# A change to a kernel

A Trainium2 kernel in raw Bass. Each change is traced through the code before it is run; then its result is given, and at the end why.

## The inputs

From the reference program:

~~~python
kernel_name = 'mk_seq_preln_d4_jaxref_r8_a78c78'
~~~

The reference program's inputs, by name, type and shape:

~~~text
L0_attn_x: float32 [16, 256, 128]
L0_attn_Wq: float32 [128, 1024]
L0_attn_Wk: float32 [128, 1024]
L0_attn_Wv: float32 [128, 1024]
L0_attn_Wg: float32 [128, 1024]
L0_attn_Wo: float32 [1024, 128]
L0_attn_w1: float32 [128, 342]
L0_attn_w2: float32 [128, 342]
L0_attn_w3: float32 [342, 128]
L0_attn_g_attn: float32 [128]
L0_attn_g_ffn: float32 [128]
L0_ffn_weight: float32 [128, 128]
L0_ffn_bias: float32 [128]
L1_attn_Wq: float32 [128, 128]
L1_attn_bq: float32 [128]
L1_attn_Wk: float32 [128, 128]
L1_attn_bk: float32 [128]
L1_attn_Wv: float32 [128, 128]
L1_attn_bv: float32 [128]
L1_attn_Wo: float32 [128, 128]
L1_attn_bo: float32 [128]
L1_ffn_wg: float32 [128, 8]
L1_ffn_w1: float32 [8, 128, 512]
L1_ffn_b1: float32 [8, 512]
L1_ffn_w2: float32 [8, 512, 128]
L1_ffn_b2: float32 [8, 128]
L2_attn_Wq: float32 [128, 128]
L2_attn_Wk: float32 [128, 128]
L2_attn_Wv: float32 [128, 128]
L2_attn_Wo: float32 [128, 128]
L2_ffn_ln1_g: float32 [128]
L2_ffn_ln1_b: float32 [128]
L2_ffn_w1: float32 [512, 128]
L2_ffn_b1: float32 [512]
L2_ffn_ln2_g: float32 [512]
L2_ffn_ln2_b: float32 [512]
L2_ffn_w2: float32 [128, 512]
L2_ffn_b2: float32 [128]
L3_attn_ln_gamma: float32 [128]
L3_attn_ln_beta: float32 [128]
L3_attn_W_in: float32 [128, 512]
L3_attn_b_in: float32 [512]
L3_attn_conv_w: float32 [4, 256]
L3_attn_conv_b: float32 [256]
L3_attn_W_x: float32 [256, 96]
L3_attn_W_dt: float32 [64, 256]
L3_attn_b_dt: float32 [256]
L3_attn_A_log: float32 [256, 16]
L3_attn_D: float32 [256]
L3_attn_W_out: float32 [256, 128]
L3_attn_b_out: float32 [128]
L3_ffn_router_w: float32 [128, 8]
L3_ffn_router_b: float32 [8]
L3_ffn_w1: float32 [8, 128, 512]
L3_ffn_b1: float32 [8, 512]
L3_ffn_w2: float32 [8, 512, 128]
L3_ffn_b2: float32 [8, 128]
L3_ffn_ln_g: float32 [128]
L3_ffn_ln_b: float32 [128]
~~~

## The kernel

This version passes the check below. Parts that the changes do not touch are left out, as marked.

~~~python
from contextlib import ExitStack
import concourse.bass as bass
import numpy as np
from concourse import mybir
F32 = mybir.dt.float32
BF16 = mybir.dt.bfloat16
I32 = mybir.dt.int32
ALU = mybir.AluOpType
ACT = mybir.ActivationFunctionType
AXX = mybir.AxisListType.X
ds = bass.ds
P = 128
SEQ = 256
NSEQ = 16
# ... lines 15 to 20 left out
def wait_apart(eng, g, sem, value):
    eng.wait_ge(sem, value)
    g.waits = (g.waits + 1) % 64
    scrap = g.scrap[:, g.waits:g.waits + 1]
    if eng is g.pool:
        eng.tensor_tensor(scrap, g.ones[:, 0:1], g.ones[:, 0:1], ALU.mult)
    else:
        eng.memset(scrap, 0.0)
# ... lines 29 to 44 left out
class Space:
    def __init__(self, nc, layer):
        self.nc, self.layer, self.ctx = nc, layer, ExitStack()
    def __call__(self, name, shape, dt=F32):
        return self.ctx.enter_context(self.nc.sbuf_tensor(f"{self.layer}_{name}", shape, dt))
    def close(self):
        self.ctx.close()
def constants():
# ... lines 53 to 58 left out
    mid = np.where(same & (loc_t >= half) & (loc_u >= half) & (u <= t), 1.0, 0.0)
    mid -= np.where(same & (loc_t < half) & (loc_u < half) & (u > t), 1.0, 0.0)
    m64 = np.where((t >= blk) & (u >= blk) & (u <= t), 1.0, 0.0)
    m64 = m64 + np.where((t < blk) & (u < blk) & (u > t), 1.0, 0.0)
    after, upto = np.where(u > t, 1.0, 0.0), np.where(u <= t, 1.0, 0.0)
    c["gate_sums"] = np.stack([np.concatenate([mid, m64, after], 1), np.concatenate([mid, m64, upto], 1)], 1)
    seen = (t >= u).astype(np.int32)
    c["seen"] = np.concatenate([seen, seen], 1).astype(np.int32)
    c["head_ones"] = np.stack([(t < DK), (t >= DK)], 1)
    c["upto"] = upto
# ... lines 69 to 81 stand in the diff
    c["causal"] = np.concatenate([own, np.zeros((P, P)), own], 1)
    return {k: np.ascontiguousarray(v if v.dtype == np.int32 else v.astype(np.float32)) for k, v in c.items()}
def seq_cols(s):
    return ds(s * (2 * P), 2 * P)
def halves(ap):
    return ap.rearrange("p (a b) -> p a b", a=2)
def load(nc, g):
    g.loaded = nc.alloc_semaphore("loaded")
    sig = Signals(nc, "load")
    sb = Space(nc, "load")
# ... lines 92 to 95 left out
    with nc.Block() as block:
        @block.sync
        def _(sp):
            for dst, src in g.first:
                sp.dma_start(dst, src).then_inc(g.loaded, 16)
        @block.gpsimd
        def _(pool):
            pool.memset(g.ident[:, :], 0.0).then_inc(made, 1)
# ... lines 104 to 107 left out
            pool.affine_select(out=g.ident[:, :], in_=g.ident[:, :], compare_op=ALU.not_equal, fill=1.0,
                               base=0, pattern=[[-1, P]], channel_multiplier=1).then_inc(made, 1)
        @block.vector
        def _(dve):
            dve.wait_ge(g.loaded, 16 * len(g.first))
# ... lines 113 to 119 left out
class Norm:
    def __init__(self, g, sb, sig, eps2=None):
# ... lines 122 to 127 left out
    def vector(self, dve):
        g = self.g
        var = g.mv[:, :].rearrange("p (t k) -> p t k", k=2)[:, :, 1]
        dve.tensor_scalar(self.t[:, :], var, LN_EPS, None, ALU.add).then_inc(self.sum_ready, 1)
        dve.wait_ge(self.rs_ready, 1)
        if self.eps2 is None:
            return
        dve.tensor_tensor(self.t2[:, :], var, g.rs[:, :], ALU.mult).then_inc(self.sum2_ready, 1)
        dve.wait_ge(self.sum2_ready, 1)
        dve.tensor_tensor(self.t2[:, :], self.t2[:, :], g.rs[:, :], ALU.mult).then_inc(self.sum2_ready, 1)
        dve.wait_ge(self.sum2_ready, 2)
        dve.tensor_scalar(self.t2[:, :], self.t2[:, :], self.eps2, None, ALU.add).then_inc(self.sum2_ready, 1)
        dve.wait_ge(self.rs2_ready, 1)
        dve.tensor_tensor(g.rs12[:, :], g.rs2[:, :], g.rs[:, :], ALU.mult).then_inc(self.both_ready, 1)
        dve.wait_ge(self.both_ready, 1)
    def gpsimd(self, pool):
        g = self.g
        pool.wait_ge(self.sum_ready, 1)
        pool.tensor_tensor(g.rs[:, :], self.t[:, :], g.neg_half[:, 0:NTILE], ALU.pow).then_inc(self.rs_ready, 1)
# ... lines 147 to 154 left out
class Finish:
    def __init__(self, g, sb, sig, n=2):
        self.g = g
        self.st = [sb(f"fin_st{u}", [P, 2, 6]) for u in range(n)]
        self.mv = [sb(f"fin_mv{u}", [P, 4]) for u in range(n)]
        self.st_ready, self.mv_ready = sig("fin_st", n), sig("fin_mv", n)
    def vector(self, dve, u, i, s, x_ready):
        g = self.g
        wait_apart(dve, g, x_ready, i + 1)
        for h in range(2):
            ins = dve.bn_stats(self.st[u][:, h, :], g.x[:, ds(s * (2 * P) + h * P, P)])
        ins.then_inc(self.st_ready[u], 1)
        wait_apart(dve, g, self.st_ready[u], i + 1)
        for h in range(2):
            ins = dve.bn_aggr(self.mv[u][:, 2 * h:2 * h + 2], self.st[u][:, h, :])
        ins.then_inc(self.mv_ready[u], 1)
        dve.wait_ge(self.mv_ready[u], i + 1)
        dve.tensor_copy(g.mv[:, ds(s * 4, 4)], self.mv[u][:, :])
def gla(nc, g):
    sb, sig = Space(nc, "gla"), Signals(nc, "gla")
    pb = g.pb
    QK, EX, SC, OB, TB = pb[0:2], pb[2:4], pb[4:6], pb[6], pb[7]
# ... lines 177 to 186 left out
    qm = [sb(f"qm{k}", [P, 2, P]) for k in range(2)]
# ... lines 188 to 197 left out
    prep, zeroed, later_loaded = sig("prep"), sig("zeroed"), sig("loads")
    x0_ready, hn_ready, hT_psum, hT_ready = sig("x0"), sig("hn"), sig("hTp"), sig("hT")
    v_psum, v_ready, g_psum, gabs, gexp, gln, lna_ready = (
        sig("vp"), sig("v"), sig("gp"), sig("gabs"), sig("gexp"), sig("gln"), sig("lna"))
    qk_psum, sq_ready, ss_ready, ssc_ready, rn_ready, vs_ready = (
        sig("qk"), sig("sq"), sig("ss"), sig("ssc"), sig("rn"), sig("vs"))
    e_psum, ex_ready, qkx_ready = sig("ep"), sig("ex"), sig("qkx")
    s_psum, sc_ready, cr_ready, o_psum, on_ready, oT_psum, oT_ready = (
# ... lines 206 to 209 left out
    with nc.Block() as block:
# ... lines 211 to 216 left out
        def _(dve):
# ... lines 218 to 223 left out
            with dve.Fori(0, NSEQ) as i:
# ... lines 225 to 239 left out
                for step in range(HP + 2):
                    if step < HP:
                        k = step % 2
                        dve.wait_ge(ex_ready, at(i, step))
                        q, kk = halves(QK[k][:, 0:256]), halves(QK[k][:, 256:512])
# ... lines 245 to 433 left out
def swiglu(nc, g):
    sb, sig = Space(nc, "ffn"), Signals(nc, "ffn")
    U = range(2)
# ... lines 437 to 445 left out
    fin = Finish(g, sb, sig)
# ... lines 447 to 449 left out
    hT_psum, hT_ready, ab_psum, e_ready, e1_ready, sig_ready, as_ready, m_ready, o_psum, z_ready, x_ready = (
        sig("hTp", 2), sig("hT", 2), sig("abp", 2), sig("e", 2), sig("e1", 2), sig("sg", 2), sig("as", 2),
        sig("m", 2), sig("op", 2), sig("z", 2), sig("x", 2))
    A = [g.pb[4 * u] for u in U]
    B = [g.pb[4 * u + 1] for u in U]
# ... lines 455 to 555 left out
    def __init__(self, eng, sems, i, per, items=(0, 1)):
        self.eng, self.sems, self.i, self.per, self.n, self.items = eng, sems, i, per, 0, items
    def step(self, f, apart=None):
# ... lines 559 to 568 left out
def normalised(dve, g, out, s, scale):
    for h in range(2):
        ins = dve.tensor_scalar(out[:, h, :], g.x[:, ds(s * (2 * P) + h * P, P)], mean_of(g, s * 2 + h),
                                scale_of(scale, s * 2 + h), ALU.subtract, ALU.mult)
    return ins
# ... lines 574 to 609 left out
    sb, sig = Space(nc, "mx"), Signals(nc, "mx")
    U = range(2)
    norm = Norm(g, sb, sig)
    fin = Finish(g, sb, sig)
    xn = [sb(f"xn{u}", [P, 2, P]) for u in U]
# ... lines 615 to 620 left out
    xT = [sb(f"xT{u}", [P, SEQ]) for u in U]
    wT = sb("wT", [P, P])
    wq_steps, wT_psum, wT_ready = sig("wq"), sig("wTp"), sig("wT")
    steps, xd_ready, xT_psum, xT_ready, o_psum, x_ready = (
        sig("steps", 2), sig("xd", 2), sig("xTp", 2), sig("xT", 2), sig("op", 2), sig("x", 2))
# ... lines 626 to 680 left out
    sb, sig = Space(nc, "ca"), Signals(nc, "ca")
    U = range(2)
    norm = Norm(g, sb, sig)
    fin = Finish(g, sb, sig)
    QS = float(P) ** -0.5
    bqs = sb("bqs", [P, 1])
    xn = [sb(f"xn{u}", [P, 2, P]) for u in U]
    xT = [sb(f"xT{u}", [P, SEQ]) for u in U]
# ... lines 689 to 692 left out
    mx = [sb(f"mx{u}", [P, 2]) for u in U]
    sums = [sb(f"sums{u}", [P, 2]) for u in U]
    rinv = [sb(f"rinv{u}", [P, 2]) for u in U]
    pT = [sb(f"pT{u}", [P, 3 * P]) for u in U]
    cT = [sb(f"cT{u}", [P, SEQ]) for u in U]
# ... lines 698 to 702 left out
     p_ready, rinv_ready, pT_psum, pT_ready, c_psum, cT_ready, o_psum, z_ready, x_ready) = [sig(n, 2) for n in names]
    B = [[g.pb[4 * u + j] for j in range(4)] for u in U]
# ... lines 705 to 814 left out
E_N, HID = 8, 512
HC = HID // P
GT = 4
# ... lines 818 to 821 left out
    sb, sig = Space(nc, name), Signals(nc, name)
    U = range(2)
    norm = Norm(g, sb, sig)
    xn = [sb(f"xn{u}", [P, 2, P]) for u in U]
    xT = [sb(f"xT{u}", [P, SEQ]) for u in U]
    lg = sb("lg", [P, NTILE * E_N])
    xn_ready, xT_psum, xT_ready, kept, lg_psum, lg_ready = (
        sig("xn", 2), sig("xTp", 2), sig("xT", 2), sig("kept", 2), sig("lgp", 2), sig("lg", 2))
# ... lines 830 to 834 left out
    done, exp_ready, oh_ready, cum_psum, cum_ready = sig("done"), sig("exp"), sig("oh"), sig("cump"), sig("cum")
# ... lines 836 to 997 left out
def experts(nc, g, name, w1, b1, w2, b2, last):
    sb, sig = Space(nc, name), Signals(nc, name)
    GW = GT * P
    xg = [sb(f"xg{k}", [P, GW]) for k in range(2)]
    cg = sb("cg", [P, GT * E_N])
    cT = sb("cT", [E_N, GW])
# ... lines 1004 to 1006 left out
    rs, ve = sb("rs", [P, GT]), sb("ve", [P, GT])
    func = ACT.Gelu if last else ACT.Relu
    xg_ready, cg_ready, cT_psum, cT_ready, b_psum, acc_ready = (
# ... lines 1010 to 1012 left out
    y_psum, sum_ready, x_ready, st_ready, mv_ready, ve_ready, rs_ready, ln_ready = (
# ... lines 1014 to 1017 left out
    with nc.Block() as block:
# ... lines 1019 to 1040 left out
        def _(pe):
            with pe.Fori(0, NGROUP) as i:
                pe.wait_ge(xg_ready, i + 1)
                for e in range(E_N + 1):
# ... lines 1045 to 1056 left out
                    if e == 1:
                        pe.wait_ge(cT_ready, i + 1)
# ... lines 1059 to 1075 left out
        def _(dve):
            with dve.Fori(0, NGROUP) as i:
# ... lines 1078 to 1104 left out
                if not last:
                    dve.tensor_copy(g.mv[:, ds(i * (GT * 2), GT * 2)], mv[:, :, :].rearrange("p t k -> p (t k)"))
                    dve.tensor_copy(g.x[:, cols], flat).then_inc(x_ready, 1)
                    dve.wait_ge(x_ready, i + 1)
# ... lines 1109 to 1131 left out
    experts(nc, g, "e1", g.e1_w1, g.e1_b1, g.e1_w2, g.e1_b2, False)
def router3(nc, g):
    router(nc, g, "r3", g.r3_w, g.r3_b, True)
# ... lines 1135 to 1332 stand in the diff
    sb, sig = Space(nc, "tm"), Signals(nc, "tm")
    U = range(2)
    norm = Norm(g, sb, sig, eps2=1e-5)
    fin = Finish(g, sb, sig)
    C4 = HID // P
    W2 = P + 1
    part = sb("part", [P, 2])
    scale = sb("scale", [P, 2])
# ... lines 1341 to 1347 left out
    xn = [sb(f"xn{u}", [P, 2, P]) for u in U]
    xT = [sb(f"xT{u}", [P, SEQ]) for u in U]
# ... lines 1350 to 1358 left out
     z_ready, z2_ready, x_ready) = [sig(n, 2) for n in names]
    B = [[g.pb[4 * u + j] for j in range(4)] for u in U]
    with nc.Block() as block:
        @block.vector
        def _(dve):
# ... lines 1364 to 1386 left out
            dve.tensor_copy(scale[:, :], unit[:, :]).then_inc(w_ready, 1)
# ... lines 1388 to 1391 left out
            with dve.Fori(0, NSEQ // 2) as i:
                for u in U:
                    normalised(dve, g, xn[u], i * 2 + u, g.rs12).then_inc(xn_ready[u], 1)
                for u in U:
                    dve.wait_ge(o_psum[u], i + 1)
# ... lines 1397 to 1401 left out
                    dve.scalar_tensor_tensor(out=m2[u][:, :], in0=o[:, :, P + 1], scalar=1.0 / HID, in1=m2[u][:, :],
                                             op0=ALU.mult, op1=ALU.subtract).then_inc(m2_ready[u], 1)
# ... lines 1404 to 1482 left out
DI, NS, DR = 256, 16, 64
ND = DI // P
SG = 2
NG = NS // SG
def mamba(nc, g):
    sb, sig = Space(nc, "mb"), Signals(nc, "mb")
    norm = Norm(g, sb, sig, eps2=1e-5)
    st, mv = sb("st", [P, 2, 6]), sb("mv", [P, 4])
    R = range(2)
    win = sb("win", [P, 2 * DI])
    bin_ = sb("bin", [P, 4])
    A = sb("A", [P, ND, NS])
    x0 = [sb(f"x0{k}", [P, 2, P]) for k in R]
    xn = sb("xn", [P, 2, P])
    xT = sb("xT", [P, SEQ])
    up = sb("up", [P, ND, SEQ + 3])
    cv = sb("cv", [P, ND, SEQ])
    rs = sb("rs", [P, ND, SEQ])
# ... lines 1501 to 1504 left out
    bc32, part = sb("bc32", [P, SEQ]), sb("part", [P, SEQ], BF16)
    bc = [sb(f"bc{k}", [P, SEQ], BF16) for k in R]
    sel = sb("sel", [P, 2 * NS], BF16)
# ... lines 1508 to 1524 left out
     rest_ready, mid_ready, bc_ready) = \
        [sig(n) for n in names]
    RING, YB = g.pb[0:4], g.pb[4]
    TB, UB, RB = g.pb[5], g.pb[6], g.pb[7]
# ... lines 1529 to 1605 left out
    def pe_prepare(pe, s, k, stage):
        if stage == 0:
            pe.wait_ge(xn_ready, s + 1)
            for h in range(2):
                ins = pe.transpose(TB[:, h * P:(h + 1) * P], xn[:, h, :], g.ident[:, :])
            ins.then_inc(xT_psum, 1)
        if stage == 1:
            pe.wait_ge(xT_ready, s + 1)
            for c in range(4):
                ins = pe.matmul((UB, RB)[c // 2][:, (c % 2) * 256:(c % 2 + 1) * 256], win[:, c * P:(c + 1) * P],
                                xT[:, :], start=True, stop=True)
            ins.then_inc(ur_psum, 1)
        if stage == 4:
            pe.wait_ge(uc_ready, s + 1)
            for j, w in enumerate((W_dx, W_bc)):
                for c in range(ND):
                    ins = pe.matmul(TB[:, j * 256:(j + 1) * 256], w[:, c, :], uc[k][:, c, :], start=(c == 0),
                                    stop=(c == ND - 1))
            ins.then_inc(xd_psum, 1)
        if stage == 5:
            pe.wait_ge(xd_ready, s + 1)
            for c in range(ND):
                ins = pe.matmul(UB[:, c * 256:(c + 1) * 256], W_dt[:, c * P:(c + 1) * P], xd[:, :],
                                start=True, stop=True)
            ins.then_inc(d_psum, 1)
# ... lines 1631 to 1654 left out
    def dve_finish(dve, s, k):
        dve.wait_ge(y_psum, s * NS + NS)
        for c in range(ND):
            ins = dve.scalar_tensor_tensor(out=yy[:, c, :], in0=uc[k][:, c, :], scalar=g.m_D[:, c:c + 1],
                                           in1=YB[:, c * 256:(c + 1) * 256], op0=ALU.mult, op1=ALU.add)
        ins.then_inc(yy_ready, 1)
        dve.wait_ge(yy_ready, s * 2 + 1)
        dve.tensor_tensor(yy[:, :, :], yy[:, :, :], gr[k][:, :, :], ALU.mult).then_inc(yy_ready, 1)
# ... lines 1663 to 1678 left out
    def act_scan(act, s, k, grp):
        for c in range(ND):
            for j in range(SG):
                n = grp * SG + j
                ins = act.activation(dA[grp % 2][:, c, j, 1:SEQ], delta[k][:, c, 1:SEQ], ACT.Exp,
                                     scale=A[:, c, n:n + 1])
# ... lines 1685 to 1706 left out
    def turns(start, body, end):
        def run(eng):
            start(eng)
            body(eng, 0, 0, 1)
            with eng.Fori(0, NSEQ // 2 - 1) as i:
                body(eng, i * 2 + 1, 1, i * 2 + 2)
                body(eng, i * 2 + 2, 0, i * 2 + 3)
            body(eng, NSEQ - 1, 1, None)
            end(eng)
        return run
# ... lines 1717 to 1754 left out
    def pe_start(pe):
        for stage in range(STAGES):
            pe_prepare(pe, 0, 0, stage)
        pe.wait_ge(bc_ready, 1)
        for n in range(4):
            pe_broadcast(pe, 0, 0, n)
    def pe_body(pe, s, k, nxt):
        for grp in range(NG):
            if nxt is not None and grp == (NS - 4) // SG:
                pe.wait_ge(bc_ready, nxt + 1)
            for n in (grp * SG, grp * SG + 1):
                pe_sum(pe, s, k, n)
                if n + 4 < NS:
                    pe_broadcast(pe, s, k, n + 4)
                elif nxt is not None:
                    pe_broadcast(pe, nxt, 1 - k, n + 4 - NS)
            if nxt is not None and grp in PE_WHEN:
                pe_prepare(pe, nxt, 1 - k, PE_WHEN[grp])
        pe_out(pe, s, k)
    def nothing(eng):
        pass
    with nc.Block() as block:
# ... lines 1777 to 1800 left out
        def _(act):
            act.activation(A[:, :, :], g.A_log[:, :, :], ACT.Exp).then_inc(a_ready, 1)
# ... lines 1803 to 1816 left out
def store(nc, g, out):
    sig = Signals(nc, "store")
    stored = sig("stored")
    with nc.Block() as block:
        @block.sync
        def _(sp):
            sp.dma_start(out.rearrange("b (h p) d -> p (b h) d", p=P),
                         g.x[:, :].rearrange("p (t d) -> p t d", d=P)).then_inc(stored, 16)
            sp.wait_ge(stored, 16)
# ... lines 1826 to 1828 left out
def program(nc, ins, consts, out):
    g = Globals()
    ctx = ExitStack()
    with ctx:
        def sb(name, shape, dt=F32):
            return ctx.enter_context(nc.sbuf_tensor(name, shape, dt))
        g.pb = [ctx.enter_context(nc.psum_tensor(f"bank{b}", [P, 512], F32)) for b in range(8)]
        g.x = sb("x", [P, NTILE * P])
        g.mv = sb("mv", [P, NTILE * 2])
        g.rs, g.rs2, g.rs12 = sb("rs", [P, NTILE]), sb("rs2", [P, NTILE]), sb("rs12", [P, NTILE])
        g.ident, g.neg_half, g.ones = sb("ident", [P, P]), sb("neg_half", [P, NTILE]), sb("ones", [P, P])
        g.scrap, g.waits, g.pool = sb("scrap", [P, 64]), 0, nc.gpsimd
        g.zeros, g.xT, g.coef = sb("zeros", [P, NTILE]), sb("xT_or_y", [P, NTILE * P]), sb("coef", [P, NTILE * E_N])
        g.y = g.xT
        g.loads = [(g.x[:, :].rearrange("p (t d) -> p t d", d=P),
                    ins["L0_attn_x"].rearrange("b (h p) d -> p (b h) d", p=P))]
        def weight(name, src, shape, dt=F32):
            t = sb(name, shape, dt)
            g.loads.append((t[tuple([slice(None)] * len(shape))], src))
            return t
        def whole(t):
            return t[tuple([slice(None)] * len(t.shape))]
# ... lines 1851 to 1854 left out
            return weight(name, v.rearrange("(a n) -> a n", a=1), [1, v.shape[0]])
        def const(name, dt=F32):
            return weight("c_" + name, consts[name], list(consts[name].shape), dt)
# ... lines 1858 to 1864 stand in the diff
        g.Wg = weight("Wg", ins["L0_attn_Wg"], [P, HEADS * DK])
        g.Wo = weight("Wo", ins["L0_attn_Wo"].rearrange("(c p) n -> p c n", p=P), [P, HP, P])
# ... lines 1867 to 1871 left out
        g.first, g.loads = g.loads, []
# ... lines 1873 to 1890 left out
        g.expert_loads = [(whole(g.e3_w1), ins["L3_ffn_w1"].rearrange("e p h -> p e h")),
                          (whole(g.e3_b1), ins["L3_ffn_b1"]),
# ... lines 1893 to 1900 stand in the diff
        g.l2_g1, g.l2_s1 = (weight("l2_" + n, ins["L2_ffn_ln1_" + n], [P, 1]) for n in "gb")
        g.l2_g2, g.l2_s2 = (weight("l2_2" + n, ins["L2_ffn_ln2_" + n], [P, HC]) for n in "gb")
# ... lines 1903 to 1919 left out
def laid_out(inputs):
    a = {k: np.asarray(v) for k, v in inputs.items()}
    def down(v):
        return v.reshape(-1, P).T
    for n in ("L1_ffn_b1", "L3_ffn_b1"):
        a[n] = a[n].reshape(E_N, HC, P).transpose(2, 0, 1)
# ... lines 1926 to 1935 stand in the diff
              "L3_attn_b_in", "L3_attn_conv_b", "L3_attn_b_dt", "L3_attn_D"):
        a[n] = down(a[n])
    a["L3_attn_conv_w"] = a["L3_attn_conv_w"].reshape(4, 2, P).transpose(2, 1, 0)
    return a
def kernel(**inputs):
# ... lines 1941 to 1943 left out
    arrays, ins, consts = {}, {}, {}
# ... lines 1945 to 1947 left out
        ins[name] = nc.dram_tensor(f"in_{name}", a.shape, mybir.dt.from_np(a.dtype), kind="ExternalInput").ap()
    for name, a in constants().items():
        arrays[f"const_{name}"] = a
        consts[name] = nc.dram_tensor(f"const_{name}", a.shape, mybir.dt.from_np(a.dtype), kind="ExternalInput").ap()
# ... lines 1952 to 1955 left out
~~~

## The check

Each version is built for the chip and then run in the instruction-level simulator with its race detector on. The run must end, and the outputs must be finite and agree with the reference within bounds. A version can fail by a data race, a semaphore race, a deadlock, NaN or inf, wrong values, a read of memory that it has not written, or a refusal by the build. The simulator fills memory that was never written with NaN and refuses most reads of bytes that still belong to an earlier tile.

## Change 1, to the kernel above

~~~diff
--- before.py
+++ after.py
@@ -69,13 +69,17 @@
     c["expert_order"] = np.broadcast_to(8.0 - np.arange(8), (P, 8))
     freq = np.exp(np.arange(0, 8, 2, dtype=np.float32) * np.float32(-np.log(10000.0) / 8))
     ang = (np.arange(SEQ, dtype=np.float32)[:, None] * freq).T
-    rope = np.zeros((4, 32, SEQ), np.float32)
-    rope[:, 0:8:2], rope[:, 1:8:2] = np.cos(ang), -np.sin(ang)
-    c["rope_q"] = rope.reshape(P, SEQ)
-    rope = rope.copy()
-    rope[:, 8] = 1.0
-    c["rope_k"] = rope.reshape(P, SEQ)
-    c["key_one"] = (t % 32 == 8).astype(np.float32).reshape(P, 1)
+    rope = np.zeros((P // 8, 8, SEQ), np.float32)
+    rope[:, 0::2], rope[:, 1::2] = np.cos(ang), -np.sin(ang)
+    c["rope"] = rope.reshape(P, SEQ)
+    rows = np.zeros((P, 2, 3, 2, 8, 8), np.float32)
+    for side, order in enumerate((Q_PARTS, K_PARTS)):
+        for prod, part in enumerate(order):
+            for r in range(P):
+                rows[r, side, part, r // 8 % 2, prod, r % 8] = 1.0
+    c["part_rows"] = rows.reshape(P, 6, P)
+    c["pair_rows"] = np.where(u // 16 == np.arange(8), 1.0, 0.0)
+    c["max_rows"] = np.where((u < 64) & (u % 32 < 24) & (u % 8 == np.arange(8)), 1.0, 0.0)
     c["part_sum"] = np.where((u < 96) & (u % 32 == np.arange(32)), 1.0, 0.0)
     c["part_signs"] = np.concatenate([np.where(u >= 32, -1.0, 0.0), np.where(u >= 64, -1.0, 0.0)], 1)
     own = np.where(t <= u, 0.0, -3e38)
@@ -1135,198 +1139,331 @@
 def experts3(nc, g):
     experts(nc, g, "e3", g.e3_w1, g.e3_b1, g.e3_w2, g.e3_b2, True)
 RH, HD = 16, 8
-RG = RH // 4
+RP = RH // 2
+Q_PARTS, K_PARTS = (0, 0, 1, 0, 2, 1), (0, 1, 0, 2, 0, 1)
 def rope_attention(nc, g):
     sb, sig = Space(nc, "ra"), Signals(nc, "ra")
-    U = range(2)
     norm = Norm(g, sb, sig)
-    fin = Finish(g, sb, sig)
+    fin = Finish(g, sb, sig, 1)
     SC = float(HD) ** -0.5
-    xn = [sb(f"xn{u}", [P, 2, P]) for u in U]
-    xT = [sb(f"xT{u}", [P, SEQ]) for u in U]
-    q = [sb(f"q{u}", [P, RG, SEQ]) for u in U]
-    k = [sb(f"k{u}", [P, RG, SEQ]) for u in U]
-    v = [sb(f"v{u}", [P, 2, RH, HD + 1]) for u in U]
-    mx = [sb(f"mx{u}", [P, RG, 2, 4, 32]) for u in U]
-    NPT = 4
-    pT = [[sb(f"pT{u}_{b}", [P, 512]) for b in range(NPT)] for u in U]
-    rinv = [sb(f"rinv{u}", [P, 2, RH]) for u in U]
-    cn = [sb(f"cn{u}", [P, 2, P]) for u in U]
-    cT = [sb(f"cT{u}", [P, SEQ]) for u in U]
-    zeroed, experts_loaded = sig("zeroed"), sig("loads")
-    names = ["xn", "xTp", "xT", "qkp", "q", "kk", "vp", "v", "mp", "mx", "mTp", "qm", "sp", "p", "cp", "rinv", "cn",
-             "cTp", "cT", "op", "x"]
-    (xn_ready, xT_psum, xT_ready, qk_psum, q_ready, k_ready, v_psum, v_ready, m_psum, mx_ready, mT_psum, qm_ready,
-     s_psum, p_ready, c_psum, rinv_ready, cn_ready, cT_psum, cT_ready, o_psum, x_ready) = [sig(n, 2) for n in names]
-    B = [[g.pb[4 * u + j] for j in range(4)] for u in U]
-    def pairs(bank):
-        return bank[:, :].rearrange("p (a t) -> p a t", a=2)
-    def scores_bank(u, h):
-        return B[u][1 + h % 3]
-    def ctx_of(u):
-        return B[u][0][:, 0:2 * RH * (HD + 1)].rearrange("p (a h d) -> p a h d", a=2, h=RH)
+    R = range(2)
+    base, sel = sb("base", [P, 6, P]), sb("sel", [P, 6, RP, P], BF16)
+    max_of, identb = sb("max_of", [P, RP], BF16), sb("identb", [P, P], BF16)
+    xn, xT = sb("xn", [P, 2, P]), sb("xT", [P, SEQ])
+    qk = sb("qk", [P, 2 * SEQ])
+    parts = [sb(f"part{j}", [P, 2 * SEQ], BF16) for j in range(3)]
+    kk = [sb(f"k{k}", [P, RP, SEQ], BF16) for k in R]
+    qz = [sb(f"q{k}", [P, RP, 2 * SEQ], BF16) for k in R]
+    v = [sb(f"v{k}", [P, 2, RH, 32]) for k in R]
+    mx, mrest = sb("mx", [P, 2, 2, RP]), sb("mrest", [P, 2, 2, RP])
+    mb = sb("mb", [P, 2, 2, 32], BF16)
+    neg = sb("neg", [P, 2 * SEQ], BF16)
+    pT = [sb(f"pT{b}", [P, 2 * SEQ]) for b in range(4)]
+    cs = sb("cs", [P, 4, SEQ])
+    rinv = sb("rinv", [P, 2, RH])
+    cn, cT = sb("cn", [P, 2, P]), sb("cT", [P, SEQ])
+    CT, SB, PR = g.pb[0:2], g.pb[2:4], g.pb[4:8]
+    loads, zeroed, built = sig("loads"), sig("zeroed"), sig("built")
+    names = ["xn", "xTp", "xT", "qkp", "vp", "v", "rope", "hi", "rest", "mid", "low", "kp", "qp", "kc", "qc", "mp",
+             "mx", "mh", "mr", "mm", "ml", "mTp", "neg", "sp", "p", "cp", "c0", "c1", "cTp", "rinv", "cn", "cnTp",
+             "cnT", "op", "x"]
+    (xn_ready, xT_psum, xT_ready, qk_psum, v_psum, v_ready, rope_ready, hi_ready, rest_ready, mid_ready, low_ready,
+     k_psum, q_psum, k_ready, q_ready, m_psum, mx_ready, mh_ready, mrest_ready, mm_ready, ml_ready, mT_psum,
+     neg_ready, s_psum, p_ready, c_psum, cs0_ready, cs1_ready, ct_psum, rinv_ready, cn_ready, cnT_psum, cnT_ready,
+     o_psum, x_ready) = [sig(n) for n in names]
+    def first(s):
+        return isinstance(s, int) and s == 0
+    def dve_prepare(dve, s, k, step):
+        if step == 0:
+            normalised(dve, g, xn, s, g.rs).then_inc(xn_ready, 1)
+        if step == 1:
+            dve.wait_ge(qk_psum, s + 1)
+            if not first(s):
+                dve.wait_ge(low_ready, s)
+            dve.tensor_tensor(halves(qk[:, :]), halves(PR[1][:, :]),
+                              g.rope[:, :].unsqueeze(1).broadcast_to([P, 2, SEQ]), ALU.mult).then_inc(rope_ready, 1)
+        if 2 <= step < 6:
+            b = step - 2
+            dve.wait_ge(k_psum, s * 4 + (b + 1))
+            dve.tensor_copy(kk[k][:, 2 * b:2 * b + 2, :], halves(PR[0][:, :])).then_inc(k_ready, 1)
+        if 3 <= step < 7:
+            for h in range(4 * (step - 3), 4 * (step - 3) + 4):
+                dve.wait_ge(m_psum, s * RH + (h + 1))
+                dve.tensor_reduce(mx[:, :, h % 2, h // 2], halves(PR[2 + h % 2][:, :]), AXX, ALU.max)\
+                    .then_inc(mx_ready, 1)
+        if step == 7:
+            dve.wait_ge(mx_ready, s * RH + RH)
+            dve.tensor_scalar(mb[:, :, :, 0:8], mx[:, :, :, :], -1.0, None, ALU.mult).then_inc(mh_ready, 1)
+            dve.wait_ge(mh_ready, s + 1)
+            for t in range(2):
+                ins = dve.scalar_tensor_tensor(out=mrest[:, t, :, :], in0=mx[:, t, :, :], scalar=-1.0,
+                                               in1=mb[:, t, :, 0:8], op0=ALU.mult, op1=ALU.subtract)
+            ins.then_inc(mrest_ready, 1)
+            dve.wait_ge(mrest_ready, s + 1)
+            dve.tensor_copy(mb[:, :, :, 8:16], mrest[:, :, :, :]).then_inc(mm_ready, 1)
+            dve.wait_ge(mm_ready, s + 1)
+            dve.tensor_tensor(mb[:, :, :, 16:24], mrest[:, :, :, :], mb[:, :, :, 8:16], ALU.subtract)\
+                .then_inc(ml_ready, 1)
+    def pool_prepare(pool, s):
+        pool.wait_ge(rope_ready, s + 1)
+        pool.tensor_copy(parts[0][:, :], qk[:, :]).then_inc(hi_ready, 1)
+        pool.wait_ge(hi_ready, s + 1)
+        pool.tensor_tensor(qk[:, :], qk[:, :], parts[0][:, :], ALU.subtract).then_inc(rest_ready, 1)
+        pool.wait_ge(rest_ready, s + 1)
+        pool.tensor_copy(parts[1][:, :], qk[:, :]).then_inc(mid_ready, 1)
+        pool.wait_ge(mid_ready, s + 1)
+        pool.tensor_tensor(parts[2][:, :], qk[:, :], parts[1][:, :], ALU.subtract).then_inc(low_ready, 1)
+    def act_prepare(act, s, k, step):
+        if step == 0:
+            act.wait_ge(xT_psum, s + 1)
+            act.activation(xT[:, :], PR[0][:, 0:256], ACT.Copy).then_inc(xT_ready, 1)
+        if step == 1:
+            act.wait_ge(v_psum, s + 1)
+            act.activation(v[k][:, :, :, 0:HD], PR[0][:, 256:512].rearrange("p (a h d) -> p a h d", a=2, h=RH),
+                           ACT.Copy).then_inc(v_ready, 1)
+        if 2 <= step < 6:
+            b = step - 2
+            act.wait_ge(q_psum, s * 4 + (b + 1))
+            for a in range(2):
+                rows = slice(64 * a, 64 * a + 64)
+                ins = act.activation(qz[k][rows, 2 * b:2 * b + 2, a * 256:(a + 1) * 256], halves(PR[1][rows, :]),
+                                     ACT.Copy)
+            ins.then_inc(q_ready, 1)
+        if step == 7:
+            act.wait_ge(mT_psum, s + 1)
+            for a in range(2):
+                ins = act.activation(neg[32 * a:32 * a + 32, a * 256:(a + 1) * 256],
+                                     PR[0][32 * a:32 * a + 32, 0:256], ACT.Copy)
+            ins.then_inc(neg_ready, 1)
+    def pe_maxima(pe, s, k, h):
+        if h >= 2:
+            pe.wait_ge(mx_ready, s * RH + (h - 1))
+        for t in range(2):
+            c = (h % 2) * 256 + t * P
+            ins = pe.matmul(PR[2 + h % 2][:, t * 256:(t + 1) * 256], qz[k][:, h // 2, c:c + P], kk[k][:, h // 2, :],
+                            start=True, stop=True)
+        ins.then_inc(m_psum, 1)
+    def pe_prepare(pe, s, k, step):
+        if step == 0:
+            pe.wait_ge(xn_ready, s + 1)
+            for h in range(2):
+                ins = pe.transpose(PR[0][:, h * P:(h + 1) * P], xn[:, h, :], g.ident[:, :])
+            ins.then_inc(xT_psum, 1)
+        if step == 1:
+            pe.wait_ge(xT_ready, s + 1)
+            for j, w in enumerate((g.l2_Wq, g.l2_Wk)):
+                ins = pe.matmul(PR[1][:, j * 256:(j + 1) * 256], w[:, :], xT[:, :], start=True, stop=True)
+            ins.then_inc(qk_psum, 1)
+            for h in range(2):
+                ins = pe.matmul(PR[0][:, 256 + h * P:256 + (h + 1) * P], xT[:, h * P:(h + 1) * P], g.l2_Wv[:, :],
+                                start=True, stop=True)
+            ins.then_inc(v_psum, 1)
+        if 2 <= step < 6:
+            b = step - 2
+            if b == 0:
+                pe.wait_ge(low_ready, s + 1)
+                pe.wait_ge(v_ready, s + 1)
+            for side, (bank, done, psum) in enumerate(((PR[1], q_ready, q_psum), (PR[0], k_ready, k_psum))):
+                if b:
+                    pe.wait_ge(done, s * 4 + b)
+                for c in range(2):
+                    for j in range(3):
+                        ins = pe.matmul(bank[:, c * 256:(c + 1) * 256], sel[:, 3 * side + j, 2 * b + c, :],
+                                        parts[j][:, side * 256:(side + 1) * 256], start=(j == 0), stop=(j == 2))
+                ins.then_inc(psum, 1)
+        if step == 7:
+            pe.wait_ge(ml_ready, s + 1)
+            for t in range(2):
+                ins = pe.matmul(PR[0][0:64, t * P:(t + 1) * P], mb[:, t, :, :].rearrange("p a r -> p (a r)"),
+                                identb[:, :], start=True, stop=True)
+            ins.then_inc(mT_psum, 1)
+    def pe_scores(pe, s, k, p):
+        if p == 0:
+            pe.wait_ge(neg_ready, s + 1)
+        for t in range(2):
+            if p or not first(s):
+                pe.wait_ge(p_ready, s * RH + (2 * p + t - 1))
+            pe.matmul(SB[t][:, :], kk[k][:, p, t * P:(t + 1) * P], qz[k][:, p, :], start=True, stop=False)
+            pe.matmul(SB[t][:, :], max_of[:, p:p + 1].broadcast_to([P, P]), neg[:, :], start=False, stop=True)\
+                .then_inc(s_psum, 1)
+    def pe_context(pe, s, k, p, a):
+        h = 2 * p + a
+        if a == 0:
+            pe.wait_ge(p_ready, s * RH + (2 * p + 2))
+        rows = slice(32 * (h % 4), 32 * (h % 4) + 32)
+        c = (h // 4 % 2) * 256
+        for t in range(2):
+            ins = pe.matmul(CT[h // 8][rows, c:c + 256], v[k][:, t, h, :],
+                            pT[2 * (p % 2) + t][:, a * 256:(a + 1) * 256], start=(t == 0), stop=(t == 1))
+        if a:
+            ins.then_inc(c_psum, 1)
+    def act_exp(act, s, p):
+        for t in range(2):
+            act.wait_ge(s_psum, s * RH + (2 * p + t + 1))
+            if t == 0 and (p >= 2 or not first(s)):
+                act.wait_ge(c_psum, s * RP + (p - 1))
+            act.activation(pT[2 * (p % 2) + t][:, :], SB[t][:, :], ACT.Exp, scale=SC).then_inc(p_ready, 1)
+    def pe_finish(pe, s, step):
+        if step == 1:
+            pe.wait_ge(cs0_ready, s + 1)
+            pe.wait_ge(cs1_ready, s + 1)
+            for t in range(2):
+                for a in range(4):
+                    ins = pe.transpose(PR[2 + t][:, a * P:(a + 1) * P], cs[:, a, t * P:(t + 1) * P], g.ident[:, :])
+            ins.then_inc(ct_psum, 1)
+        if step == 2:
+            pe.wait_ge(cn_ready, s + 1)
+            for t in range(2):
+                ins = pe.transpose(PR[2][:, t * P:(t + 1) * P], cn[:, t, :], g.ident[:, :])
+            ins.then_inc(cnT_psum, 1)
+        if step == 3:
+            pe.wait_ge(cnT_ready, s + 1)
+            for t in range(2):
+                ins = pe.matmul(PR[3][:, t * P:(t + 1) * P], cT[:, t * P:(t + 1) * P], g.l2_Wo[:, :],
+                                start=True, stop=True)
+            ins.then_inc(o_psum, 1)
+    def act_finish(act, s, step):
+        if step == 0:
+            act.wait_ge(c_psum, s * RP + RP)
+            act.activation(cs[:, 0:2, :], halves(CT[0][:, :]), ACT.Copy).then_inc(cs0_ready, 1)
+        if step == 2:
+            act.wait_ge(cnT_psum, s + 1)
+            act.activation(cT[:, :], PR[2][:, 0:256], ACT.Copy).then_inc(cnT_ready, 1)
+    def dve_finish(dve, s, step):
+        if step == 0:
+            dve.wait_ge(c_psum, s * RP + RP)
+            dve.tensor_copy(cs[:, 2:4, :], halves(CT[1][:, :])).then_inc(cs1_ready, 1)
+        if step == 1:
+            dve.wait_ge(ct_psum, s + 1)
+            views = [PR[2 + t][:, :].rearrange("p (h d) -> p h d", h=RH) for t in range(2)]
+            for t in range(2):
+                ins = dve.reciprocal(rinv[:, t, :], views[t][:, :, HD])
+            ins.then_inc(rinv_ready, 1)
+            dve.wait_ge(rinv_ready, s + 1)
+            for t in range(2):
+                ins = dve.tensor_tensor(cn[:, t, :].rearrange("p (h d) -> p h d", h=RH), views[t][:, :, 0:HD],
+                                        rinv[:, t, :].unsqueeze(2).broadcast_to([P, RH, HD]), ALU.mult)
+            ins.then_inc(cn_ready, 1)
+        if step == 3:
+            dve.wait_ge(o_psum, s + 1)
+            dve.tensor_tensor(g.x[:, seq_cols(s)], PR[3][:, 0:256], g.x[:, seq_cols(s)], ALU.add)\
+                .then_inc(x_ready, 1)
+            fin.vector(dve, 0, s, s, x_ready)
+    def turns(eng, start, body, end):
+        start(eng)
+        body(eng, 0, 0, 1)
+        with eng.Fori(0, NSEQ // 2 - 1) as i:
+            body(eng, i * 2 + 1, 1, i * 2 + 2)
+            body(eng, i * 2 + 2, 0, i * 2 + 3)
+        body(eng, NSEQ - 1, 1, None)
+        end(eng)
+    def pe_maxima_of(pe, s, k, step, which):
+        if 3 <= step < 7:
+            if step == 3 and which[0] == 0 and not first(s):
+                pe.wait_ge(x_ready, s - 1)
+            for j in which:
+                pe_maxima(pe, s, k, 4 * (step - 3) + j)
+    def pe_start(pe):
+        for step in range(8):
+            if 3 <= step < 7:
+                pe.wait_ge(q_ready, step - 2)
+                pe.wait_ge(k_ready, step - 2)
+            pe_maxima_of(pe, 0, 0, step, (0, 1, 2, 3))
+            pe_prepare(pe, 0, 0, step)
+    def pe_body(pe, s, k, nxt):
+        for step in range(RP):
+            if not first(s):
+                if step == 3:
+                    pe_finish(pe, s - 1, 3)
+            pe_scores(pe, s, k, step)
+            front = nxt is not None and 3 <= step < 7
+            if front:
+                pe.wait_ge(q_ready, nxt * 4 + (step - 2))
+                pe.wait_ge(k_ready, nxt * 4 + (step - 2))
+                if step == 3 and not first(s):
+                    pe.wait_ge(x_ready, s)
+                pe_maxima(pe, nxt, 1 - k, 4 * (step - 3))
+                pe_maxima(pe, nxt, 1 - k, 4 * (step - 3) + 1)
+            if step == 1 and not first(s):
+                pe.wait_ge(cs0_ready, s)
+                pe.wait_ge(cs1_ready, s)
+            for a in range(2):
+                if step:
+                    pe_context(pe, s, k, step - 1, a)
+                elif not first(s):
+                    pe_context(pe, s - 1, 1 - k, RP - 1, a)
+                if front:
+                    pe_maxima(pe, nxt, 1 - k, 4 * (step - 3) + 2 + a)
+            if not first(s) and step < 3:
+                pe_finish(pe, s - 1, step)
+            if nxt is not None:
+                pe_prepare(pe, nxt, 1 - k, step)
+    def pe_end(pe):
+        for a in range(2):
+            pe_context(pe, NSEQ - 1, 1, RP - 1, a)
+        for step in range(4):
+            pe_finish(pe, NSEQ - 1, step)
+    def side_body(exp, finish, prepare):
+        def body(eng, s, k, nxt):
+            for step in range(RP):
+                exp(eng, s, step)
+                if not first(s):
+                    finish(eng, s - 1, step)
+                if nxt is not None:
+                    prepare(eng, nxt, 1 - k, step)
+        return body
+    def side_start(prepare):
+        def start(eng):
+            for step in range(8):
+                prepare(eng, 0, 0, step)
+        return start
+    def side_end(finish):
+        def end(eng):
+            for step in range(4):
+                finish(eng, NSEQ - 1, step)
+        return end
     with nc.Block() as block:
         @block.sync
         def _(sp):
+            sp.dma_start(base[:, :, :], g.part_rows).then_inc(loads, 16)
+            sp.wait_ge(loads, 16)
             for dst, src in g.expert_loads:
-                sp.dma_start(dst, src).then_inc(experts_loaded, 16)
-            sp.wait_ge(experts_loaded, 16 * len(g.expert_loads))
+                sp.dma_start(dst, src).then_inc(loads, 16)
+            sp.wait_ge(loads, 16 * (len(g.expert_loads) + 1))
         @block.vector
         def _(dve):
+            for k in R:
+                dve.memset(v[k][:, :, :, HD:32], 1.0)
+            dve.memset(neg[:, :], 0.0)
+            dve.memset(mb[:, :, :, :], 0.0).then_inc(zeroed, 1)
+            dve.tensor_copy(max_of[:, :], g.max_rows[:, :])
+            dve.tensor_copy(identb[:, :], g.ident[:, :])
             norm.vector(dve)
-            for u in U:
-                dve.memset(mx[u][:, :, :, :, :], 0.0).then_inc(zeroed, 1)
-                dve.memset(v[u][:, :, :, HD:HD + 1], 1.0).then_inc(zeroed, 1)
-            dve.wait_ge(zeroed, 4)
-            with dve.Fori(0, NSEQ // 2) as i:
-                for u in U:
-                    normalised(dve, g, xn[u], i * 2 + u, g.rs).then_inc(xn_ready[u], 1)
-                for u in U:
-                    dve.wait_ge(qk_psum[u], i + 1)
-                    for a in range(2):
-                        ins = dve.tensor_tensor(q[u][:, 2 * a:2 * a + 2, :], pairs(B[u][1 + a]),
-                                                g.rope_q[:, :].unsqueeze(1).broadcast_to([P, 2, SEQ]), ALU.mult)
-                    ins.then_inc(q_ready[u], 1)
-                    for a in range(2):
-                        ins = dve.scalar_tensor_tensor(out=k[u][:, 2 * a:2 * a + 2, :], in0=pairs(B[u][(3, 0)[a]]),
-                                                       scalar=g.key_one[:, 0:1],
-                                                       in1=g.rope_k[:, :].unsqueeze(1).broadcast_to([P, 2, SEQ]),
-                                                       op0=ALU.add, op1=ALU.mult)
-                    ins.then_inc(k_ready[u], 1)
-                for a in range(RG):
-                    for j in range(4):
-                        for u in U:
-                            dve.wait_ge(m_psum[u], i * RH + (4 * a + j + 1))
-                            dve.tensor_reduce(mx[u][:, a, :, j, HD], pairs(B[u][j]), AXX, ALU.max)\
-                                .then_inc(mx_ready[u], 1)
-                for u in U:
-                    dve.wait_ge(mT_psum[u], i + 1)
-                    for a in range(2):
-                        ins = dve.scalar_tensor_tensor(out=q[u][:, 2 * a:2 * a + 2, :], in0=pairs(B[u][a]),
-                                                       scalar=-1.0, in1=q[u][:, 2 * a:2 * a + 2, :],
-                                                       op0=ALU.mult, op1=ALU.add)
-                    ins.then_inc(qm_ready[u], 1)
-                for u in U:
-                    dve.wait_ge(c_psum[u], i * RH + RH)
-                    dve.reciprocal(rinv[u][:, :, :], ctx_of(u)[:, :, :, HD]).then_inc(rinv_ready[u], 1)
-                for u in U:
-                    dve.wait_ge(rinv_ready[u], i + 1)
-                    dve.tensor_tensor(cn[u][:, :, :].rearrange("p a (h d) -> p a h d", h=RH),
-                                      ctx_of(u)[:, :, :, 0:HD],
-                                      rinv[u][:, :, :].unsqueeze(3).broadcast_to([P, 2, RH, HD]), ALU.mult)\
-                        .then_inc(cn_ready[u], 1)
-                for u in U:
-                    s = i * 2 + u
-                    dve.wait_ge(o_psum[u], i + 1)
-                    dve.tensor_tensor(g.x[:, seq_cols(s)], B[u][2][:, 0:256], g.x[:, seq_cols(s)], ALU.add)\
-                        .then_inc(x_ready[u], 1)
-                for u in U:
-                    fin.vector(dve, u, i, i * 2 + u, x_ready[u])
+            dve.wait_ge(loads, 16)
+            for j in range(6):
+                ins = dve.tensor_tensor(sel[:, j, :, :], base[:, j, :].unsqueeze(1).broadcast_to([P, RP, P]),
+                                        g.pair_rows[:, :].unsqueeze(2).broadcast_to([P, RP, P]), ALU.mult)
+            ins.then_inc(built, 1)
+            dve.wait_ge(zeroed, 1)
+            turns(dve, side_start(dve_prepare), side_body(lambda e, s, p: None, dve_finish, dve_prepare),
+                  side_end(dve_finish))
         @block.gpsimd
         def _(pool):
+            for k in R:
+                ins = pool.memset(qz[k][:, :, :], 0.0)
+            ins.then_inc(zeroed, 1)
             norm.gpsimd(pool)
+            with pool.Fori(0, NSEQ) as s:
+                pool_prepare(pool, s)
         @block.scalar
         def _(act):
-            act.wait_ge(zeroed, 4)
-            with act.Fori(0, NSEQ // 2) as i:
-                for u in U:
-                    act.wait_ge(xT_psum[u], i + 1)
-                    act.activation(xT[u][:, :], B[u][0][:, 0:256], ACT.Copy).then_inc(xT_ready[u], 1)
-                for u in U:
-                    act.wait_ge(v_psum[u], i + 1)
-                    act.activation(v[u][:, :, :, 0:HD],
-                                   B[u][1][:, 0:256].rearrange("p (a h d) -> p a h d", a=2, h=RH), ACT.Copy)\
-                        .then_inc(v_ready[u], 1)
-                for h in range(RH):
-                    for u in U:
-                        act.wait_ge(s_psum[u], i * RH + (h + 1))
-                        if h >= NPT:
-                            act.wait_ge(c_psum[u], i * RH + (h - NPT + 1))
-                        act.activation(pT[u][h % NPT][:, :], scores_bank(u, h)[:, :], ACT.Exp, scale=SC)\
-                            .then_inc(p_ready[u], 1)
-                for u in U:
-                    act.wait_ge(cT_psum[u], i + 1)
-                    act.activation(cT[u][:, :], B[u][1][:, 0:256], ACT.Copy).then_inc(cT_ready[u], 1)
+            act.wait_ge(zeroed, 2)
+            turns(act, side_start(act_prepare), side_body(act_exp, act_finish, act_prepare), side_end(act_finish))
         @block.tensor
         def _(pe):
-            def quad(t, u, h):
-                j = h % 4
-                return t[u][32 * j:32 * j + 32, h // 4, :]
-            with pe.Fori(0, NSEQ // 2) as i:
-                for u in U:
-                    pe.wait_ge(xn_ready[u], i + 1)
-                    for h in range(2):
-                        ins = pe.transpose(B[u][0][:, h * P:(h + 1) * P], xn[u][:, h, :], g.ident[:, :])
-                    ins.then_inc(xT_psum[u], 1)
-                for u in U:
-                    pe.wait_ge(xT_ready[u], i + 1)
-                    for w, banks in ((g.l2_Wq, (1, 2)), (g.l2_Wk, (3, 0))):
-                        for a in range(RG):
-                            ins = pe.matmul(B[u][banks[a // 2]][:, (a % 2) * 256:(a % 2 + 1) * 256], w[:, a, :],
-                                            xT[u][:, :], start=True, stop=True)
-                    ins.then_inc(qk_psum[u], 1)
-                for u in U:
-                    pe.wait_ge(q_ready[u], i + 1)
-                    for h in range(2):
-                        ins = pe.matmul(B[u][1][:, h * P:(h + 1) * P], xT[u][:, h * P:(h + 1) * P], g.l2_Wv[:, :],
-                                        start=True, stop=True)
-                    ins.then_inc(v_psum[u], 1)
-                for a in range(RG):
-                    for u in U:
-                        if a == 0:
-                            pe.wait_ge(k_ready[u], i + 1)
-                            pe.wait_ge(v_ready[u], i + 1)
-                        for j in range(4):
-                            h = 4 * a + j
-                            if a:
-                                pe.wait_ge(mx_ready[u], i * RH + (h - 3))
-                            for t in range(2):
-                                ins = pe.matmul(B[u][j][:, t * 256:(t + 1) * 256],
-                                                quad(q, u, h)[:, t * P:(t + 1) * P], quad(k, u, h),
-                                                start=True, stop=True)
-                            ins.then_inc(m_psum[u], 1)
-                for u in U:
-                    pe.wait_ge(mx_ready[u], i * RH + RH)
-                    for a in range(RG):
-                        for t in range(2):
-                            ins = pe.transpose(B[u][a // 2][:, (a % 2) * 256 + t * P:(a % 2) * 256 + (t + 1) * P],
-                                               mx[u][:, a, t, :, :].rearrange("p j r -> p (j r)"), g.ident[:, :])
-                    ins.then_inc(mT_psum[u], 1)
-                for step in range(RH + 2):
-                    for u in U:
-                        if step < RH:
-                            h = step
-                            if h == 0:
-                                pe.wait_ge(qm_ready[u], i + 1)
-                            if h >= 3:
-                                pe.wait_ge(p_ready[u], i * RH + (h - 2))
-                            for t in range(2):
-                                ins = pe.matmul(scores_bank(u, h)[:, t * 256:(t + 1) * 256],
-                                                quad(k, u, h)[:, t * P:(t + 1) * P], quad(q, u, h),
-                                                start=True, stop=True)
-                            ins.then_inc(s_psum[u], 1)
-                    for u in U:
-                        if step >= 2:
-                            h = step - 2
-                            pe.wait_ge(p_ready[u], i * RH + (h + 1))
-                            for a in range(2):
-                                for t in range(2):
-                                    ins = pe.matmul(ctx_of(u)[:, a, h, :],
-                                                    pT[u][h % NPT][:, t * 256 + a * P:t * 256 + (a + 1) * P],
-                                                    v[u][:, t, h, :], start=(t == 0), stop=(t == 1))
-                            ins.then_inc(c_psum[u], 1)
-                for u in U:
-                    pe.wait_ge(cn_ready[u], i + 1)
-                    pe.wait_ge(p_ready[u], i * RH + RH)
-                    for h in range(2):
-                        ins = pe.transpose(B[u][1][:, h * P:(h + 1) * P], cn[u][:, h, :], g.ident[:, :])
-                    ins.then_inc(cT_psum[u], 1)
-                for u in U:
-                    pe.wait_ge(cT_ready[u], i + 1)
-                    for h in range(2):
-                        ins = pe.matmul(B[u][2][:, h * P:(h + 1) * P], cT[u][:, h * P:(h + 1) * P], g.l2_Wo[:, :],
-                                        start=True, stop=True)
-                    ins.then_inc(o_psum[u], 1)
+            pe.wait_ge(zeroed, 2)
+            pe.wait_ge(built, 1)
+            turns(pe, pe_start, pe_body, pe_end)
     sb.close()
     sig.close()
 def ternary_mlp(nc, g):
@@ -1858,7 +1995,8 @@
         g.gate_sums, g.seen, g.head_ones = const("gate_sums"), const("seen", I32), const("head_ones")
         g.causal, g.upto, g.expert_order = const("causal"), const("upto"), const("expert_order")
         g.part_sum, g.part_signs = const("part_sum"), const("part_signs")
-        g.rope_q, g.rope_k, g.key_one = const("rope_q"), const("rope_k"), const("key_one")
+        g.rope, g.pair_rows, g.max_rows = const("rope"), const("pair_rows"), const("max_rows")
+        g.part_rows = consts["part_rows"]
         g.Wq = weight("Wq", ins["L0_attn_Wq"], [P, HEADS * DK])
         g.Wk = weight("Wk", ins["L0_attn_Wk"], [P, HEADS * DK])
         g.Wv = weight("Wv", ins["L0_attn_Wv"], [P, HEADS * DK])
@@ -1893,8 +2031,7 @@
                           (whole(g.e3_w2), ins["L3_ffn_w2"].rearrange("e (c p) d -> p e c d", p=P)),
                           (whole(g.e3_b2), ins["L3_ffn_b2"])]
         g.l3_ln_g, g.l3_ln_b = spread("l3_ln_g", ins["L3_ffn_ln_g"]), spread("l3_ln_b", ins["L3_ffn_ln_b"])
-        g.l2_Wq = weight("l2_Wq", ins["L2_attn_Wq"], [P, RG, P])
-        g.l2_Wk = weight("l2_Wk", ins["L2_attn_Wk"], [P, RG, P])
+        g.l2_Wq, g.l2_Wk = weight("l2_Wq", ins["L2_attn_Wq"], [P, P]), weight("l2_Wk", ins["L2_attn_Wk"], [P, P])
         g.l2_Wv, g.l2_Wo = weight("l2_Wv", ins["L2_attn_Wv"], [P, P]), weight("l2_Wo", ins["L2_attn_Wo"], [P, P])
         g.l2_w1 = weight("l2_w1", ins["L2_ffn_w1"], [P, HID])
         g.l2_w2 = weight("l2_w2", ins["L2_ffn_w2"], [P, HC, P])
@@ -1926,10 +2063,7 @@
     for n in ("L2_attn_Wq", "L2_attn_Wk", "L2_attn_Wv", "L2_attn_Wo"):
         a[n] = a[n].T
     for n in ("L2_attn_Wq", "L2_attn_Wk"):
-        w = a[n].reshape(P, RG, 4, HD // 2, 2)[..., 0]
-        wide = np.zeros((P, RG, 4, 32), w.dtype)
-        wide[..., 0:HD:2], wide[..., 1:HD:2] = w, w
-        a[n] = wide.reshape(P, RG, P)
+        a[n] = np.repeat(a[n].reshape(P, P // 2, 2)[:, :, 0], 2, axis=1)
     a["L2_ffn_w1"] = a["L2_ffn_w1"].T
     a["L2_ffn_w2"] = a["L2_ffn_w2"].T.reshape(4, P, P).transpose(1, 0, 2)
     for n in ("L2_ffn_ln1_g", "L2_ffn_ln1_b", "L2_ffn_ln2_g", "L2_ffn_ln2_b", "L2_ffn_b1", "L3_attn_ln_gamma", "L3_attn_ln_beta",
~~~

### Trace

1. Hunks in the diff's order.
   - Constants: `rope` [128,256], `part_rows` [128,6,128], `pair_rows` and `max_rows` [128,8] replace `rope_q`, `rope_k`, `key_one`.
   - `rope_attention`: rewritten as a pipeline over 16 sequences. Banks: `CT` = 0,1; `SB` = 2,3; `PR` = 4..7. New SBUF: `sel`, `kk`, `qz`, `parts`, `neg`, `mb`, `mx`, `cs`, `pT`. There are 35 single semaphores plus `loads`, `zeroed`, `built`. GpSimd gains a loop; the DVE, ACT and PE bodies run through `turns`.
   - `program`: const names change, `part_rows` stays in DRAM, and `l2_Wq`/`l2_Wk` become [128,128].
   - `laid_out`: Wq/Wk columns become even columns repeated twice.

2. Constants and weights. `part_rows` is built as (128,2,3,2,8,8), which is 128x768, and is reshaped to (128,6,128). `base` is [P,6,P] and is filled by `sp.dma_start(base[:, :, :], g.part_rows)`. DVE reads it after `dve.wait_ge(loads, 16)`. Could an expert load meet that wait instead? `sp.wait_ge(loads, 16)` stands before the expert loads, so only the first DMA can bring the count to 16. `Q_PARTS` has part 0 three times, part 1 twice and part 2 once, and `K_PARTS` pairs with it; six products give 48 rows per head. The shapes close.

3. Start-up ordering. `zeroed` gets one increment from the DVE `mb` memset and one from the Pool `qz` memset. ACT and PE wait for 2. DVE waits for 1, which either increment could meet. Is that ambiguous? DVE reaches the wait after `norm.vector`, which waits `rs_ready`. That comes from a Pool `pow` issued after the Pool memsets, and that `pow` waits `sum_ready`, raised by a DVE instruction after the `mb` memset. ACT/DVE queues are strict FIFO and GpSimd is FIFO per core by the Trainium skill's TensorE page, so both increments come before the wait in the normal course. No failure is forced here. `max_of` and `identb` are copied before `built`, which PE waits for.

4. Operands. `sel` and `parts` are both bf16, as are `kk` and `qz`, `mb` and `identb`, and `max_of` and `neg`; `v` and `pT` are both fp32. Pool touches only `qk` and `parts`, all SBUF. Context outputs start at partitions 0/32/64/96. Score output is 512 fp32 columns, one bank. In `pe_scores` the two matmuls share the same columns, start then accumulate. `Finish(g, sb, sig, 1)` then indexes `st_ready[0]`; what `sig(name, 1)` returns is in omitted lines, and nothing printed shows a refusal.

5. Prologue, steps 0 to 2, sequence 0.
   - DVE step 0 raises `xn_ready` to 1. PE transposes into bank 4, ACT copies `xT`, and PE step 1 raises `qk_psum` and `v_psum` to 1.
   - DVE step 1 writes `qk` and raises `rope_ready` to 1. Pool runs its four operations, ending with `low_ready` 1. ACT raises `v_ready` to 1.
   - PE step 2 has b=0. It waits `low_ready` 1 and `v_ready` 1, writes bank 5 (`q_psum` 1), then bank 4 (`k_psum` 1).
   - ACT copies `qz` and `q_ready` becomes 1. DVE step 2 does `dve.wait_ge(k_psum, s * 4 + (b + 1))`, which is 1, copies `kk`, and `k_ready` becomes 1.

   All counts match so far.

6. Prologue, step 3 on PE. `pe_start` runs `pe.wait_ge(q_ready, step - 2)` and the same for `k_ready`, both 1 and met. Next comes `pe_maxima_of(pe, 0, 0, step, (0, 1, 2, 3))`, and only after it `pe_prepare(pe, 0, 0, step)`.
   - Heads 0 and 1 take no wait; they write banks 6 and 7, and `m_psum` becomes 2.
   - Head 2 meets `pe.wait_ge(mx_ready, s * RH + (h - 1))`, so `mx_ready` must be 1.
   - `k_psum` = 2 comes from `pe_prepare` step 3 (b=1), later in PE program order.

7. Prologue, step 3 on DVE. Who supplies `mx_ready` 1? In `dve_prepare` the block `if 2 <= step < 6` stands before `if 3 <= step < 7`. At step 3, b is 1, so the first instruction is a wait for `k_psum` >= 2. Only after that wait and the `kk` copy does the loop over heads 0 to 3 reach the `tensor_reduce` that raises `mx_ready`.

   Does anything else raise `k_psum`? It is incremented only by `ins.then_inc(psum, 1)` in `pe_prepare`, once per b. Through PE step 2 the count is 1. Does anything else raise `mx_ready`? Only that reduction does.

   So PE waits for `mx_ready` 1, held behind DVE's wait for `k_psum` 2. DVE waits for `k_psum` 2, held behind PE's wait for `mx_ready` 1. That is a closed cycle. It depends on no timing, since each engine has one instruction stream and a wait blocks what follows it.

8. Could PE get past head 2 in some other way? The heads at step 3 are 4*(3-3)+j, that is 0..3, and the `h >= 2` guard is true for head 2. With s = 0 the wait value is 1, not 0. Could DVE skip the b=1 block? `side_start` calls every step from 0 to 7 with no condition, so it cannot.

9. The steady body has the same shape. At step 3 PE issues maxima 0 and 1, then in the a-loop head 2, which waits `mx_ready` nxt*16+1; `pe_prepare(pe, nxt, 1 - k, step)` follows at the end of the step. DVE's step 3 for `nxt` waits `k_psum` nxt*4+2 first. The cycle would recur there, but the prologue already stops.

10. Remaining places, briefly.
    - `SB[t]`: the wait `s * RH + (2 * p + t - 1)` equals the exp count of pair p-1, half t.
    - `pT`: pair p waits `c_psum` s*8+p-1, the context of pair p-2; it closes.
    - `CT`: contexts of s start at step 1 after `cs0_ready` and `cs1_ready` reach s.
    - `PR[2]` and `PR[3]`: the first maxima of `nxt` wait `x_ready` s, raised after DVE read bank 7; bank 6's reader is covered by `cnT_ready`.
    - `neg`: rewritten after ACT has seen the last `s_psum` of s.
    - `qz[k]` and `kk[k]` alternate, and the second buffer's previous readers are earlier PE matmuls, which the TensorE page says complete in program order.

    No overlapping access is found before the stop.

11. Weighing. The cycle of steps 6 and 7 is certain on every schedule and is reached in the first prologue pass of `rope_attention`. The `zeroed` wait of 1 and the omitted `sig(name, 1)` behaviour are lesser possibilities, the first ordered by the norm handshake. The forecast is a hang: PE on `mx_ready` and DVE on `k_psum`, with the other engines stopping behind them.

Verdict before the run: it deadlocks (chance of passing: 3 in 100).

### Result

The version deadlocked.

~~~text
DeadlockException: Deadlock detected!
simulate(): machine quiescent with 65 timeline(s) still parked — deadlock:
  core 0 I-3137: parked on SemWait { wait: SyncWait { sync_type: semaphore, id: 154, ant_name: Some("ra_kp"), wait_mode: sem_ge_imm, wait_value: Some(2), wait_reg: None }, receive_overhead_ns: 7 }
  core 0 I-3660: parked on SemWait { wait: SyncWait { sync_type: semaphore, id: 159, ant_name: Some("ra_rope"), wait_mode: sem_ge_reg, wait_value: None, wait_reg: Some("Pool_tmp_3657") }, receive_overhead_ns: 35 }
[cut]
~~~

## Trying a fix

Steps 6 and 7 already found this fault. The printed part shows I-3137 parked on `ra_kp` for 2, DVE's `k_psum` wait at prologue step 3. I-3660, on `ra_rope` with a Pool register, fits Pool waiting for the next sequence. The message is cut, so PE's `mx_ready` wait is not shown. Reordering `dve_prepare` mends prologue and loop.

~~~diff
--- before.py
+++ after.py
@@ -1183,8 +1183,4 @@
             dve.tensor_tensor(halves(qk[:, :]), halves(PR[1][:, :]),
                               g.rope[:, :].unsqueeze(1).broadcast_to([P, 2, SEQ]), ALU.mult).then_inc(rope_ready, 1)
-        if 2 <= step < 6:
-            b = step - 2
-            dve.wait_ge(k_psum, s * 4 + (b + 1))
-            dve.tensor_copy(kk[k][:, 2 * b:2 * b + 2, :], halves(PR[0][:, :])).then_inc(k_ready, 1)
         if 3 <= step < 7:
             for h in range(4 * (step - 3), 4 * (step - 3) + 4):
@@ -1192,4 +1188,8 @@
                 dve.tensor_reduce(mx[:, :, h % 2, h // 2], halves(PR[2 + h % 2][:, :]), AXX, ALU.max)\
                     .then_inc(mx_ready, 1)
+        if 2 <= step < 6:
+            b = step - 2
+            dve.wait_ge(k_psum, s * 4 + (b + 1))
+            dve.tensor_copy(kk[k][:, 2 * b:2 * b + 2, :], halves(PR[0][:, :])).then_inc(k_ready, 1)
         if step == 7:
             dve.wait_ge(mx_ready, s * RH + RH)
~~~

At step 3 DVE now reduces heads 0 to 3 first; these need only `k_ready` 1, raised at step 2. PE then reaches `pe_prepare`, raises `k_psum` to 2, and DVE's copy raises `k_ready` to 2 before PE's step 4 asks for it. Totals and tiles are unchanged, and the loop follows the same order. The remaining risks are a hidden fault in the later pipeline and DVE's `zeroed` wait of 1, which has two incrementers. Chance of passing: 77 in 100.

The patched version passed the check.

The run confirms that the order in `dve_prepare` was the fault: the loop now completes too, though not on a chip. The patch cures it, adds no wait and gives up no part of the change; prologue and loop share the function, so no other place needs mending. The forecast's "these need only `k_ready` 1" is false: `pe_start` also waits for `q_ready` 1. Nor is it forced that `k_ready` reaches 2 before PE's step 4 asks for it: PE may reach that wait first and is then held until the copy is done. DVE's `zeroed` wait of 1 stayed and drew no objection.

## Why change 1 failed

The rule comes from the code: each engine runs one instruction stream, and a wait holds everything behind it, so two engines must not each hold, behind a wait, the increment that the other waits for, and the same goes for a longer ring of engines. Before the change, within each loop pass PE issued all key projections before any maxima, and DVE wrote all keys before its first `tensor_reduce`, so the two orders agreed. A chip would hang too: the Trainium skill's page on debugging hangs lists an unsatisfiable set of semaphore waits as a cause.

The trace in hindsight. The verdict was right, and steps 6 and 7 decided it. One side remark is false: step 4 says Pool touches only `qk` and `parts`, but Pool also memsets `qz` and writes `g.rs` in the norm's `pow`. Those are SBUF too, so nothing turned on it.

Step 4 left open what `sig(name, 1)` returns, resting on left-out lines. The failing version was built and simulated, so indexing `st_ready[0]` did not stop the build. The `zeroed` wait of 1 in step 3 is also in the patched version and drew no objection there. Step 9's recurrence in the steady body was not reached, since the prologue stops first. Step 10's findings on later sequences were not exercised by the failing run; the patched version ran all of them and passed.

To carry over. When a kernel is rewritten as per-engine step functions, list each engine's waits and increments in program order. Check that no engine waits for an increment that another engine issues only after waiting, directly or through further engines, for this engine's later work.
